# A change to a kernel

A Trainium2 kernel in raw Bass for eight cores. Each change is traced through the code before it is run; then its result is given, and at the end why.

## The inputs

From the reference program:

~~~python
kernel_name = 'mk_recurrent_d1_jaxref_1024_2bf1dd'
~~~

The reference program's inputs, by name, type and shape, before any split over the cores:

~~~text
L0_attn_u: float32 [8, 4096, 1024]
L0_attn_in_proj_w: float32 [4240, 1024]
L0_attn_conv_w: float32 [2176, 4]
L0_attn_conv_b: float32 [2176]
L0_attn_conv_w_bw: float32 [2176, 4]
L0_attn_conv_b_bw: float32 [2176]
L0_attn_dt_bias: float32 [16]
L0_attn_dt_bias_bw: float32 [16]
L0_attn_A_log: float32 [16]
L0_attn_A_b_log: float32 [16]
L0_attn_D: float32 [16]
L0_attn_D_b: float32 [16]
L0_attn_norm_w: float32 [2048]
L0_attn_out_proj_w: float32 [1024, 2048]
L0_ffn_weight: float32 [1024, 1024]
L0_ffn_bias: float32 [1024]
~~~

## The kernel

This version passes the check below. Parts that the changes do not touch are left out, as marked.

~~~python
import numpy as np
import ml_dtypes
from contextlib import ExitStack
import concourse.bass as bass
import concourse.mybir as mybir
from concourse.bass_utils import run_bass_kernel_spmd
F32 = mybir.dt.float32
BF16 = mybir.dt.bfloat16
FP8 = mybir.dt.float8e4
I32 = mybir.dt.int32
AF = mybir.ActivationFunctionType
ALU = mybir.AluOpType
BF = ml_dtypes.bfloat16
D = 1024
L = 4096
DIN = 2048
NH = 16
G = 256
NG = L // G
Q = 128
NC = L // Q
NEG = -1.0e30
EPS = 1e-5
TINY = 1e-30
ENGINES = ("pe", "act", "dve", "pool", "sp")
class Unit:
    def __init__(self, eng, steps, after, us, land, table, slot, turn, rank):
        self.eng, self.steps, self.after = eng, steps, after
        self.us, self.land, self.table, self.slot = us, land, table, slot
        self.turn, self.rank = turn, rank
        self.value = 0
        self.waits = []
        self.seen = {}
def flat(tokens):
    for t in tokens:
        if t is None:
            continue
        if isinstance(t, (list, tuple)):
            yield from flat(t)
        else:
            yield t
class Plan:
    def __init__(self):
        self.units = []
        self.turn = 0
        self.rank = None
    def put(self, eng, steps, after, us, table=None):
        if not isinstance(steps, list):
            steps = [steps]
        rank = self.turn if self.rank is None else self.rank
        land = 0.25 if eng == "pe" else 0.12
        self.units.append(Unit(eng, steps, sorted(set(flat(after))), us, land, table, None,
                               self.turn, rank))
        return len(self.units) - 1
    def dma(self, eng, slot, step, after, kb, us=0.5, rate=180.0, lat=None):
        land = lat or 2.0 + kb / rate
        rank = self.turn if self.rank is None else self.rank
        self.units.append(Unit(eng, [step], sorted(set(flat(after))), us, land, None, slot,
                               self.turn, rank))
        return len(self.units) - 1
# ... lines 61 to 84 left out
        done = self.done = [0.0] * n
        start = self.start = [0.0] * n
        know = {e: {} for e in ENGINES}
        count = self.count = {}
        free = dict.fromkeys(ENGINES, 0.0)
        can = {e: [] for e in ENGINES}
        table = None
        phase = sorted(u.turn for u in self.units if u.table)
        order = {e: [] for e in ENGINES}
        for i, u in enumerate(self.units):
            if not left[i]:
                can[u.eng].append((i, 0.0))
        for _ in range(n):
            best = None
            for e in ENGINES:
                ready = can[e]
                if e == "act":
                    ready = [x for x in ready if not self.units[x[0]].table
                             or self.units[x[0]].turn <= phase[0]]
                if ready:
                    at = max(free[e], min(t for _, t in ready))
                    if best is None or at < best[0]:
                        best = (at, e, ready)
            at, e, ready = best
            now = [x for x in ready if x[1] <= at]
            def rank(x):
                return self.units[x[0]].rank, x[0]
            pick = min(now, key=rank)
            can[e].remove(pick)
            i = pick[0]
            u = self.units[i]
            cost = u.us
            self.settle(i, know[e], count)
            cost += (0.1 if e == "pe" else 0.06) * len(u.waits)
            if u.table is not None and u.table != table:
                cost += 1.3
                table = u.table
            start[i] = at
            free[e] = at + cost
            done[i] = at + cost + u.land
            order[e].append(i)
            if e == "act" and u.table:
                phase.remove(u.turn)
            for j in nexts[i]:
                left[j] -= 1
                if not left[j]:
                    can[self.units[j].eng].append((j, max(done[t] for t in self.units[j].after)))
        return order
    def emit(self, eng, handle, sems, queue):
        units = [self.units[i] for i in queue]
        early = [[] for _ in units]
        if eng == "pe":
            for n in range(1, len(units)):
                if len(units[n - 1].steps) > 4:
                    early[n - 1] = [w for w in units[n].waits if w[2] < units[n - 1].value]
        for n, u in enumerate(units):
            for w in u.waits:
                if not n or w not in early[n - 1]:
                    handle.wait_ge(sems[w[0]], w[1])
            for k, step in enumerate(u.steps):
                if k == len(u.steps) - (4 if u.us < 1.2 else 2):
                    for w in early[n]:
                        handle.wait_ge(sems[w[0]], w[1])
                last = step(handle)
            last.then_inc(sems[u.slot or u.eng], 16 if u.slot else 1)
class Ring:
    def __init__(self, name, bufs):
        self.name, self.bufs = name, bufs
        self.free = [[] for _ in bufs]
        self.n = 0
    def take(self):
        i = self.n % len(self.bufs)
        self.n += 1
        return i, self.bufs[i], self.free[i]
    def give(self, i, tokens):
        self.free[i] = list(flat([tokens]))
    def all_free(self):
        return list(flat(self.free))
def pe_us(cols):
    return cols / 2300.0
def act_us(n):
    return 0.18 + n * 0.00083
def dve1(n):
    return 0.16 + n * 0.00104
def dve2(n):
    return 0.16 + n * 0.00052
def dve4(n):
    return 0.16 + n * 0.00027
def pool_us(n):
    return 0.3 + n * 0.0027
def build_consts():
    c = {}
    c["c_i128"] = np.eye(128, dtype=BF)
    tt = np.arange(128)[None, :] - np.arange(128)[:, None]
    mfw = np.where(tt < 0, NEG, 0.0).astype(np.float32)
    mbw = np.where(tt > 0, NEG, 0.0).astype(np.float32)
    tri = (tt >= 0).astype(np.float32)
    c["c_tri"] = np.stack([tri, np.ascontiguousarray(tri.T)])
    c["c_onesf"] = np.ones((128, 128), np.float32)
    rh = np.zeros((2, 128, NH, 128), dtype=BF)
    for i in range(3):
        for h in range(NH):
            rh[:, i * 16 + h, h, :] = 1.0
    for d, m in enumerate((mfw, mbw)):
        rh[d, 57 - d] = NEG
        rh[d, 64:128] = np.tile(m[0:64, 0:64], (1, 2))[:, None, :]
    c["c_rh"] = rh.reshape(2, 128, NH * 128)
    lt = np.zeros((128, 2, 2, 128), dtype=BF)
    lt[57, :, 0, 64:128] = 1.0
    lt[56, :, 1, 0:64] = 1.0
    for b in range(2):
        lt[64:128, :, b, b * 64:(b + 1) * 64] = np.eye(64, dtype=BF)[:, None, :]
    c["c_lt"] = lt
    spl = np.zeros((128, 2, 2, 64), dtype=BF)
    spl[:, 0, 0, 48:51] = 1.0
    spl[:, 1, 0, 52:55] = 1.0
    c["c_spl"] = spl
    c["c_ii"] = np.tile(np.eye(64, dtype=BF), (2, 1))
    on = np.zeros((128, 128), dtype=BF)
    on[0:3, :] = 1.0
    c["c_on3"] = on
    return c
def record(nc, dr, A, PS):
    P = Plan()
    put, dma = P.put, P.dma
    ar = A("ar", [128, 8 * 2320 + 8 * 2048], BF16)
    WX = 0
    WZ = 8 * 2320
    cd = A("cd", [128, 72, 64], BF16)
    ii = A("ii", [128, 64], BF16)
    i128 = A("i128", [128, 128], BF16)
    tri = A("tri", [128, 128], F32)
    onesf = A("onesf", [128, 128], F32)
    on3 = A("on3", [128, 128], BF16)
    ddiag = A("ddiag", [128, NH, 128], BF16)
    dvt = A("dvt", [128, NH], F32)
    cwt = A("cwt", [128, 72], F32)
    cbt = A("cbt", [128, 18], F32)
    dbt = A("dbt", [128, 32], F32)
    nega = A("nega", [128, 32], F32)
    nwt = A("nwt", [128, 16], F32)
    cst = A("cst", [128, 4], F32)
    stats = A("stats", [128, NC, 4], F32)
    dtall = A("dtall", [128, NC, NH], F32)
    ub = [A(f"u{i}", [128, D], F32) for i in range(2)]
    bns = A("bns", [128, 2, 12], F32)
    xn = A("xn", [128, D], BF16)
    xt = [A(f"xt{i}", [128, 8, G], BF16) for i in range(2)]
    stg = [A(f"stg{i}", [128, 4, 264], BF16) for i in range(5)]
    sbc = [A(f"sbc{i}", [128, 1, 264], BF16) for i in range(2)]
    cvx = [A(f"cvx{i}", [128, 4, G], BF16) for i in range(2)]
    cvb = [A(f"cvb{i}", [128, 2, G], BF16) for i in range(2)]
    xtm = [A(f"xtm{i}", [128, NH, 2, 128], BF16) for i in range(2)]
    btm = [A(f"btm{i}", [128, 2, 128], BF16) for i in range(2)]
    szb = [A(f"sz{i}", [128, DIN], BF16) for i in range(2)]
    eb = [A(f"e{i}", [128, 1024], BF16) for i in range(3)]
    gcb = [A("gc", [128, 1024], BF16)]
    gb = [A("g", [128, 2, 1024], BF16)]
    bwb = [A(f"bw{i}", [128, 1024], BF16) for i in range(2)]
    stt = [A(f"st{i}", [128, 1024], BF16) for i in range(2)]
    stmp = A("stmp", [128, 1024], F32)
    yzb = [A(f"yz{i}", [128, DIN], BF16) for i in range(3)]
    sq = A("sq", [128, 1024], BF16)
    rhb = [A("rh", [128, DIN], BF16)]
    lts = [A(f"lts{i}", [128, 2, 2, 128], BF16) for i in range(2)]
    ltt = [A("ltt", [128, 2, 128], BF16)]
    spl = [A("spl", [128, 2, 2, 64], BF16)]
    cbm = [A(f"cbm{i}", [128, G], BF16) for i in range(2)]
    dec = [A(f"dec{i}", [128, 8], F32) for i in range(2)]
    sm = [A(f"sm{i}", [128, 10, 32], F32) for i in range(2)]
    wb = [A(f"w{i}", [128, 32], BF16) for i in range(2)]
    rr = [A(f"rr{i}", [128, 5], F32) for i in range(2)]
    qs = [A("qs", [128, 3, 32], F32)]
    v8 = A("v8", [128, D], FP8)
    ost = [A("ost", [128, 512], F32)]
    fbs = A("fbs", [128, 8], F32)
    fbh = A("fbh", [128, 3, 8], BF16)
    xd2 = A("xd2", [128, DIN], BF16)
    xdn = xd2[:, 0:D]
    xdt = [xd2[:, D:DIN].rearrange("p (k t) -> p k t", k=8)]
    ps = PS("ps", [128, 4096], F32)
    WF = 0
    yt_o = 8192
    yb_o = yt_o + 2 * 2048
    fb_o = yb_o + 2048
    gf_o = fb_o + 1024
    WO = WZ
    PJ = Ring("pj", [ps[:, 0:512], ps[:, 512:1024]])
    CV = Ring("cv", [ps[:, 1024:2048]])
    SC = Ring("sc", [ps[:, 2048:3072], ps[:, 3072:4096]])
    U = Ring("u", ub)
    XT = Ring("xt", xt)
    STG = Ring("stg", stg)
    SBC = Ring("sbc", sbc)
    CVX = Ring("cvx", cvx)
    CVB = Ring("cvb", cvb)
    XTM = Ring("xtm", xtm)
    BTM = Ring("btm", btm)
    SZ = Ring("sz", szb)
    E = Ring("e", eb)
    GC = Ring("gc", gcb)
    GB = Ring("g", gb)
    BW = Ring("bw", bwb)
    ST = Ring("st", stt)
    YZ = Ring("yz", yzb[:2])
    UM = Ring("um", [yzb[2][:].bitcast(F32)])
    RH = Ring("rh", rhb)
    LTT = Ring("ltt", ltt)
    LTS = Ring("lts", lts)
    SPL = Ring("spl", spl)
    CBM = Ring("cbm", cbm)
    DEC = Ring("dec", dec)
    SMS = Ring("sms", sm)
    W = Ring("w", wb)
    RR = Ring("rr", rr)
    QS = Ring("qs", qs)
    XDN = Ring("xdn", [xdn])
    XDT = Ring("xdt", xdt)
    XN = Ring("xn", [xn])
    SQ = Ring("sq", [sq])
    STMP = Ring("stmp", [stmp])
    SCR = Ring("scr", [dr["scr"][i] for i in range(3)])
    def mm(out, lhsT, rhs, start, stop):
        return lambda e: e.matmul(out, lhsT, rhs, start=start, stop=stop)
    def act(out, in_, func, bias=None, scale=None, accum=None):
        kw = {}
        if bias is not None:
            kw["bias"] = bias
        if scale is not None:
            kw["scale"] = scale
        if accum is not None:
            kw["accum_out"] = accum
        return lambda e: e.activation(out, in_, func, **kw)
    def tt(out, a, b, op):
        return lambda e: e.tensor_tensor(out, a, b, op=op)
    def ts(out, a, s1, op0, s2=None, op1=None):
        if op1 is None:
            return lambda e: e.tensor_scalar(out, a, s1, None, op0=op0)
        return lambda e: e.tensor_scalar(out, a, s1, s2, op0=op0, op1=op1)
    def stt_(out, a, s, b, op0, op1):
        return lambda e: e.scalar_tensor_tensor(out, a, s, b, op0=op0, op1=op1)
    def cp(out, a):
        return lambda e: e.tensor_copy(out, a)
    def go(out, in_, **kw):
        return lambda e: e.dma_start(out=out, in_=in_, **kw)
    t_u0 = []
    for i in range(2):
        t_u0.append(dma("sp", f"u{i}", go(ub[i][:], dr["u"][L - (i + 1) * Q:L - i * Q, :]), [], 512,
                        lat=6.0 + 2 * i))
    k_ii = dma("sp", "k0", go(ii[:], dr["c_ii"]), [], 16, lat=8.0)
    k_cw = dma("sp", "k5", go(cwt[:], dr["cw"][1]), [], 36, lat=9.0)
    k_al = dma("sp", "k8", go(nega[:], dr["alog"][1]), [], 16, lat=10.0)
    k_dtb = dma("sp", "k7", go(dbt[:], dr["dtb"][1]), [], 16, lat=12.0)
    k_tri = dma("sp", "k1", go(tri[:], dr["c_tri"][1]), [], 64, lat=14.0)
    k_onf = dma("sp", "k2", go(onesf[:], dr["c_onesf"]), [], 64, lat=16.0)
    k_cb = dma("sp", "k6", go(cbt[:], dr["cb"][1]), [], 9, lat=18.0)
    k_spl = dma("sp", "k12", go(spl[0][:], dr["c_spl"]), [], 128, lat=20.0)
    SPL.free = [[k_spl]]
    c0 = put("dve", lambda e: e.memset(cst[:, 0:1], EPS), [], 0.1)
    c1 = put("dve", lambda e: e.memset(cst[:, 1:2], 1.0), [], 0.1)
    c2 = put("dve", lambda e: e.memset(cst[:, 2:3], TINY), [], 0.1)
    k_cst = [c0, c1, c2]
    epsb, oneb, tinyb = cst[:, 0:1], cst[:, 1:2], cst[:, 2:3]
    wxb = [ar[:, WX + b * 2048:WX + (b + 1) * 2048].rearrange("p (k m) -> p k m", k=8)
           for b in range(9)]
    wxb[8] = ar[:, WX + 8 * 2048:WX + 8 * 2048 + 1024].rearrange("p (k m) -> p k m", k=8)
    wdt = ar[:, WX + 9 * 2048:WX + 9 * 2048 + 128].rearrange("p (k m) -> p k m", k=8)
    wzb = [ar[:, WZ + b * 4096:WZ + (b + 1) * 4096].rearrange("p (k m) -> p k m", k=8)
           for b in range(4)]
    k_wdt = dma("pool", "wdt", go(wdt, dr["wdt"]), [], 64, us=1.0, lat=8.0)
    k_wx = [None] * 9
    for n, b in enumerate((8, 0, 1, 2, 3, 4, 5, 6, 7)):
        k_wx[b] = dma("pool", f"wx{b}", go(wxb[b], dr["wx"][b] if b < 8 else dr["wbc"]), [t_u0[0]],
                      1024, us=0.6,
                      lat=4.0 + 3.4 * n)
    k_i = dma("sp", "k4", go(i128[:], dr["c_i128"]), [k_wx[2]], 32, lat=6.0)
    k_dv = dma("sp", "k9", go(dvt[:], dr["dvec"][1]), [k_wx[2]], 8, lat=7.0)
    k_rh = dma("sp", "k110", go(rhb[0][:], dr["c_rh"][1]), [k_wx[4]], 512, lat=9.0)
    RH.free = [[k_rh]]
    for i in range(2):
        LTS.free[i] = [dma("sp", f"k16{i}", go(lts[i][:], dr["c_lt"]), [k_wx[4]], 128, lat=9.0)]
    k_wz = []
    for b in range(4):
        k_wz.append(dma("pool", f"wz{b}", go(wzb[b], dr["wz"][b]), [k_wx[7 - 2 * (b == 0)], k_wz[b - 1:b]],
                        2048, us=0.6, lat=9.5))
    k_on3 = dma("sp", "k3", go(on3[:], dr["c_on3"]), [k_wz[3]], 32)
    k_nw = dma("sp", "k10", go(nwt[:], dr["normw"]), [k_wz[3]], 8)
    k_fb = dma("sp", "k13", go(fbs[:], dr["fb"].rearrange("o (p j) -> (o p) j", p=128)), [k_wz[3]], 4)
    tok = k_fb
    P.rank = 3
    for i in range(3):
        c_ = put("dve", cp(fbh[:, i, :], fbs[:]), [tok], 0.19)
        if i < 2:
            tok = put("dve", tt(fbs[:], fbs[:], fbh[:, i, :], ALU.subtract), [c_], 0.19)
    k_fbd = dma("sp", "k14", go(dr["fbd"].rearrange("i (p j) -> p i j", p=128), fbh[:]), [c_], 6)
    P.rank = None
    def conv_weights(k_cw, after):
        out = []
        for j in range(6):
            sl = slice(j * 12, (j + 1) * 12)
            out.append(put("dve", tt(
                cd[:, sl, :], ii[:].unsqueeze(1).broadcast_to([128, 12, 64]),
                cwt[:, sl].unsqueeze(2).broadcast_to([128, 12, 64]), ALU.mult),
                [k_ii, k_cw, after], dve1(768)))
        return out
    def head_params(k_al, k_dv, after, after_dd):
        a = put("act", act(nega[:], nega[:], AF.Exp), [k_al, after], 0.3, table="exp")
        b = put("dve", ts(nega[:], nega[:], -1.0, ALU.mult), [a], 0.19)
        P.rank = P.turn + 1.5
        dd = put("dve", tt(
            ddiag[:], i128[:].unsqueeze(1).broadcast_to([128, NH, 128]),
            dvt[:].unsqueeze(2).broadcast_to([128, NH, 128]), ALU.mult),
            [k_i, k_dv, after_dd], dve1(2048))
        P.rank = None
        return b, dd
    t_cd = conv_weights(k_cw, [])
    t_nega, t_dd = head_params(k_al, k_dv, [], [])
    t_par = {"cd": t_cd, "cb": k_cb, "dtb": k_dtb, "nega": t_nega, "dd": t_dd, "tri": k_tri}
    def layer_norm(ci, xt_i, xt_buf, xt_free):
        ui, u, ufree = U.take()
        if ci >= NC - 2:
            t_u = t_u0[NC - 1 - ci]
        else:
            t_u = dma("sp", f"u{ui}", go(u[:], dr["u"][ci * Q:(ci + 1) * Q, :]), [ufree], 512)
        bn = bns[:, ui, :]
        a = put("dve", lambda e: e.bn_stats(bn[:, 0:6], u[:, 0:512]), [t_u], dve1(512))
        b = put("dve", lambda e: e.bn_stats(bn[:, 6:12], u[:, 512:1024]), [t_u], dve1(512))
        c = put("dve", lambda e: e.bn_aggr(stats[:, ci, 0:2], bn), [a, b], 0.21)
        d = put("act", act(stats[:, ci, 2:3], stats[:, ci, 1:2], AF.Ln, bias=epsb),
                [c, k_cst], 0.3, table="exp")
        f = put("act", act(stats[:, ci, 2:3], stats[:, ci, 2:3], AF.Exp, scale=-0.5), [d], 0.3,
                table="exp")
        xi, x, xfree = XN.take()
# ... lines 418 to 425 left out
    def ffn_input(ci, ui, u, t_x, t_m, t_r):
        k = put("pool", ts(u[:], u[:], stats[:, ci, 0:1], ALU.subtract), [t_m, t_x], pool_us(700))
        x, i, t_v, t = quantize(u, [k, t_r], ci)
        U.give(ui, [t_v])
        di, d, dfree = XDT.take()
        h = dma("sp", f"xd{di}", go(d[:], x[:].rearrange("p (k f) -> p k f", k=8),
                                   transpose=True), [t, dfree], 256, us=1.2, rate=100.0)
        XDN.give(i, [h])
        s = dma("sp", f"xds{di}", go(dr["sp_xd"][ci], d[:]), [h], 256)
        XDT.give(di, [s])
        return s
# ... lines 437 to 501 left out
    class Scan:
        def __init__(self, c, dc, cg, xm, bm, z, par, anchor):
            self.c, self.dc, self.cg, self.xg, self.bg = c, dc, cg, xm, bm
            self.z, self.par, self.anchor = z, par, anchor
            self.es, self.ds, self.ys, self.gates, self.sqs, self.ms = [], [], [], [], [], []
# ... lines 507 to 553 left out
        def outputs(self, hf):
# ... lines 555 to 564 left out
            for a in range(4):
                for j in range(2):
                    h = hf * 8 + 2 * a + j
                    steps.append(mm(sp[:, j * 512 + a * 128:j * 512 + (a + 1) * 128],
                                    e[:, (2 * a + j) * 128:(2 * a + j + 1) * 128],
                                    xg[:, h, c, :], a == 0, False))
            p2 = put("pe", steps, [t_e, self.cg["t_x"], sfree], 0.46)
            E.give(ei, [p2])
            steps = []
            for a in range(4):
                for j in range(2):
                    pr = hf * 4 + a
                    steps.append(mm(sp[:, j * 512 + a * 128:j * 512 + (a + 1) * 128],
                                    self.cf[j * 64:(j + 1) * 64, pr * 128:(pr + 1) * 128],
                                    st[j * 64:(j + 1) * 64, pr * 128:(pr + 1) * 128],
                                    False, a == 3))
            p3 = put("pe", steps, [p2, self.v0, self.st[1]], 0.23)
            self.ys.append(p3)
# ... lines 583 to 589 left out
            qi, sqb, qfree = SQ.take()
            a3 = put("act", act(sqb[:], yz[:, half], AF.Square, scale=DIN ** -0.5,
                                accum=rr_[:, hf:hf + 1]),
                     [v3, qfree, self.rr_free], act_us(1024) + 0.2)
# ... lines 594 to 636 left out
    def scan_pair(a, b):
        a.factors()
        a.weights(0)
        a.weights(1)
        b.weights(0)
        a.outputs(0)
        b.weights(1)
        a.outputs(1)
        a.carry()
        a.norm()
        b.factors()
        b.outputs(0)
        b.outputs(1)
        b.carry()
        b.norm()
# ... lines 652 to 712 left out
    def start_state():
        i, buf, free = ST.take()
        t = put("pool", lambda e: e.memset(buf[:], 0.0), [free], 1.0)
        state["i"], state["buf"], state["tok"] = i, buf, t
# ... lines 717 to 720 left out
    def ffn_weight_tile(m):
        mi, u, mfree = UM.take()
        t_u = dma("sp", "um", go(u, dr["fwt"][m * Q:(m + 1) * Q, :]), [mfree], 512)
        x, i, t_v, t = quantize(u, [t_u], None)
        UM.give(mi, [t_v])
        di, d, dfree = XDT.take()
        h = dma("sp", f"xd{di}", go(d[:], x[:].rearrange("p (k f) -> p k f", k=8),
                                   transpose=True), [t, dfree], 256, us=1.2, rate=100.0)
        XDN.give(i, [h])
        s = dma("sp", f"xds{di}", go(dr["wf"][m], d[:]), [h], 256)
        XDT.give(di, [s])
        wf_stores.append(s)
    v8r = Ring("v8", [v8])
    def quantize(src, toks, ci):
        qi, q, qfree = QS.take()
        mx, sc, s64 = [q[:, j, :] for j in range(3)]
        rq = mx
        s3 = src[:].rearrange("p (b f) -> p b f", b=32)
# ... lines 739 to 741 left out
        if ci is None:
            b = put("dve", ts(sc, mx, 1.0 / 7.5, ALU.mult, 1e-30, ALU.max), [a], 0.19)
        else:
            b0 = put("dve", ts(sc, mx, stats[:, ci, 2:3], ALU.mult), [a], 0.19)
            b = put("dve", ts(sc, sc, 1.0 / 7.5, ALU.mult, 1e-30, ALU.max), [b0], 0.19)
        c = put("dve", lambda e: e.reciprocal(rq, sc), [b], 0.35)
        if ci is None:
            d = put("dve", ts(rq, rq, 2.0 ** -6, ALU.mult), [c], 0.19)
        else:
            d = put("dve", ts(rq, rq, stats[:, ci, 2:3], ALU.mult, 2.0 ** -6, ALU.mult), [c], 0.19)
        f = put("dve", ts(s64, sc, 64.0, ALU.mult), [b], 0.19)
        vi, v, vfree = v8r.take()
        g = put("dve", lambda e: e.tensor_tensor(
            v[:].rearrange("p (b f) -> p b f", b=32), s3,
            rq.unsqueeze(2).broadcast_to([128, 32, 32]), op=ALU.mult, saturate=False),
            [d, vfree], dve1(1024))
        xi, x, xfree = XDN.take()
# ... lines 759 to 767 left out
    def a_norm(g):
        xi, xt_, xfree = XT.take()
        hs = [layer_norm(2 * g + c, xi, xt_, xfree) for c in (1, 0)]
        last_a["ln"] = [x[1] for x in hs]
        return {"xt": (xi, xt_, [x[0] for x in hs], []), "um": [x[2] for x in hs],
                "xd": []}
# ... lines 774 to 814 left out
                    for k in range(8):
                        steps.append(mm(pj[:, j * G:(j + 1) * G],
                                        wxb[b][:, k, j * 128:(j + 1) * 128], xt_[:, k, :],
                                        k == 0, k == 7))
                p = put("pe", steps, [t_xt, k_wx[b], pfree], pe_us(16 * G))
                xt_use.append(p)
                a = put("act", act(qb[:, 2 * i:2 * i + 2, 0:G],
                                   pj.rearrange("p (j t) -> p j t", j=2), AF.Copy), [p, qfree],
                        act_us(512))
                PJ.give(pi, [a])
                evs.append(a)
            if g == NG - 1:
                t_h = put("pool", lambda e, qb=qb: e.memset(qb[:, :, G:G + 3], 0.0), [qfree], 0.2)
            else:
                hqi, hb, ht, hk = halo[q]
                t_h = put("pool", cp(qb[:, :, G:G + 3], hb[:, :, 0:3]), [ht, qfree], 0.2)
                STG.give(hqi, [hk, t_h])
            s = dma("sp", f"sxs{qi}", go(dr["sp_x"][:, q * 4:(q + 1) * 4, g * G:(g + 1) * G],
                                         qb[:, :, 0:G]), [evs], 256)
            quarters.append((qb, [evs, t_h]))
            q_keep.append((qi, s))
            halo[q] = (qi, qb, evs, None)
            sp_x.append(s)
        halo["bc"] = (si, sb_, t_sb, None)
        last_a["wx"] = list(xt_use)
        spill[g] = {"x": sp_x, "bc": sp_bc, "z": {}, "y": {}, "xd": fr["xd"]}
        fr.update(quarters=quarters, bc=bc, q_keep=q_keep, z={})
    def a_conv(g, fr):
        xm, bm = XTM.take(), BTM.take()
        cg = conv_group(1, t_par, fr["quarters"], fr["bc"], xm, bm)
        for q in range(4):
            halo[q] = halo[q][:3] + ([cg["q_used"][q], fr["q_keep"][q][1]],)
        halo["bc"] = halo["bc"][:3] + ([cg["bc_used"], spill[g]["bc"]],)
        last_a["cd"] = cg["q_used"], cg["bc_used"], cg["t_cvb"]
        fr.update(xm=xm, bm=bm, cg=cg)
    def a_z(g, fr, c):
        xi, xt_, t_xt, xt_use = fr["xt"]
        zi, z, zfree = SZ.take()
        evs = []
        for nq in range(4):
            pi, pj, pfree = PJ.take()
            steps = [mm(pj, xt_[:, k, c * Q:(c + 1) * Q], wzb[nq][:, k, :], k == 0, k == 7)
                     for k in range(8)]
            p = put("pe", steps, [t_xt[1 - c], k_wz[nq], pfree], pe_us(8 * 512))
            xt_use.append(p)
            a = put("act", act(z[:, nq * 512:(nq + 1) * 512], pj, AF.Silu), [p, zfree],
                    act_us(512), table="silu")
            PJ.give(pi, [a])
            evs.append(a)
        s = dma("sp", f"szs{zi}", go(dr["sp_z"][2 * g + c], z[:]), [evs], 512)
        spill[g]["z"][c] = s
        fr["z"][c] = (zi, z, evs, s)
        if c == 0:
            XT.give(xi, xt_use)
        last_a["wz"] = list(xt_use)
    def free_group(fr, scans):
        dc, cg, xm, bm = fr["dc"], fr["cg"], fr["xm"], fr["bm"]
        XTM.give(xm[0], [[s_.p4, s_.ys] for s_ in scans])
        BTM.give(bm[0], [s_.x0 for s_ in scans])
        CVB.give(cg["cvb_i"], [[s_.ys for s_ in scans], cg["t_bt"], cg["t_cb"]])
        CBM.give(cg["cb_i"], [s_.ms for s_ in scans])
        LTS.give(dc["lt_i"], [s_.ds for s_ in scans])
        W.give(dc["w_i"], [s_.x0 for s_ in scans])
        RH.give(dc["rh"][0], [s_.ds for s_ in scans])
        GB.give(dc["g"][0], [s_.uses for s_ in scans])
    def a_scan(g, fr):
        scans = [Scan(c, fr["dc"], fr["cg"], fr["xm"][1], fr["bm"][1], fr["z"][c][1:3], t_par, 0)
                 for c in (1, 0)]
        scan_pair(*scans)
        for sc in scans:
            zi, z, evs, s = fr["z"][sc.c]
            SZ.give(zi, [sc.gates, s])
            t = dma("sp", f"sys{sc.yz_i}", go(dr["sp_y"][2 * g + sc.c], sc.yz[:]), [sc.tok], 512)
            YZ.give(sc.yz_i, [t])
            spill[g]["y"][sc.c] = t
        return scans
    def a_ffn_inputs(g, fr):
        for x in fr["um"]:
            fr["xd"].append(ffn_input(*x))
    fr = {NG - 1: a_norm(NG - 1)}
    P.turn = 1
    a_ffn_inputs(NG - 1, fr[NG - 1])
    P.turn = 0
    a_decays(NG - 1, fr[NG - 1])
    a_front(NG - 1, fr[NG - 1])
    P.turn = 1
    a_conv(NG - 1, fr[NG - 1])
    P.turn = 0
    fr[NG - 2] = a_norm(NG - 2)
    P.turn, P.rank = 2, 0.5
    a_front(NG - 2, fr[NG - 2])
    P.turn, P.rank = 1, None
    for c in (1, 0):
        a_z(NG - 1, fr[NG - 1], c)
    a_ffn_inputs(NG - 2, fr[NG - 2])
    for g in range(NG - 1, -1, -1):
        i = NG - g
        P.turn = 2 * i
        scans = a_scan(g, fr[g])
        free_group(fr[g], scans)
        dc = fr[g]["dc"]
        last_a["scan"] = scans
        if g:
            P.rank = P.turn - 0.5
            a_decays(g - 1, fr[g - 1])
            P.rank = None
            if g < NG - 1:
                a_front(g - 1, fr[g - 1])
        if g > 1:
            fr[g - 2] = a_norm(g - 2)
        P.turn = 2 * i + 1
        if g > 1:
            a_ffn_inputs(g - 2, fr[g - 2])
        if g:
            a_conv(g - 1, fr[g - 1])
            for c in (1, 0):
                a_z(g - 1, fr[g - 1], c)
        if 2 <= i <= 9:
            ffn_weight_tile(i - 2)
        if g == NG - 4:
            for b in range(4):
                wo_casts.append(dma("pool", f"wo{b}", go(dr["wob"][:, b * 4:(b + 1) * 4, :],
                                                         dr["wo"][:, b * 4:(b + 1) * 4, :]),
                                    [k_wz, scans[0].p4, wo_casts[b - 1:b]], 2048, us=1.0,
                                    rate=130.0))
    P.turn = 2 * NG
    for q in range(4):
        STG.give(halo[q][0], [halo[q][3]])
    SBC.give(halo["bc"][0], [halo["bc"][3]])
    YZ.bufs.append(yzb[2])
    YZ.free.append(UM.free[0])
    YZ.n = 2 * NG
    old = last_a["wx"]
    done_dt = [dc["t_w"], dc["t_lt"]]
    k_cw2 = dma("sp", "k5", go(cwt[:], dr["cw"][0]), [t_cd], 36)
    k_cb2 = dma("sp", "k6", go(cbt[:], dr["cb"][0]), [last_a["cd"], t_par["cb"], CV.all_free()], 9)
    k_dtb2 = dma("sp", "k7", go(dbt[:], dr["dtb"][0]), [done_dt], 16)
    k_al2 = dma("sp", "k8", go(nega[:], dr["alog"][0]), [done_dt], 16)
    k_dv2 = dma("sp", "k9", go(dvt[:], dr["dvec"][0]), [t_dd], 8)
    k_tri2 = dma("sp", "k1", go(tri[:], dr["c_tri"][0]), [done_dt], 64)
    k_rh2 = dma("sp", "k110", go(rhb[0][56:128, :], dr["c_rh"][0, 56:128, :]), [RH.free], 288)
    RH.free = [[k_rh2]]
    wfv = ar[:, WF:WF + 8192].rearrange("p (m k f) -> p m k f", m=8, k=8)
    k_wf = dma("sp", "wfl", go(wfv, dr["wf"].rearrange("m p k f -> p m k f")),
               [old, wf_stores], 2048)
    t_cd2 = conv_weights(k_cw2, [last_a["cd"]])
    t_nega2, t_dd2 = head_params(k_al2, k_dv2, [done_dt],
                                 [e[2] for s_ in last_a["scan"] for e in s_.es])
    t_par = {"cd": t_cd2, "cb": k_cb2, "dtb": k_dtb2, "nega": t_nega2, "dd": t_dd2,
             "tri": k_tri2}
    fbt = ar[:, fb_o:fb_o + 1024]
    z_fb = put("pool", lambda e: e.memset(fbt, 0.0), [old], 0.9)
    k_fbt = dma("sp", "k15", go(fbt[0:3, :], dr["fbd"]), [k_fbd, z_fb], 6)
    start_state()
    YT = Ring("yt", [ar[:, yt_o + i * 2048:yt_o + (i + 1) * 2048].rearrange(
        "p (k t) -> p k t", k=16) for i in range(2)])
    YB = Ring("yb", [ar[:, yb_o + i * 2048:yb_o + (i + 1) * 2048] for i in range(1)])
    GF = Ring("gf", [ar[:, gf_o + i * 1024:gf_o + (i + 1) * 1024] for i in range(2)])
    for r in (YT, YB, GF):
        for i in range(len(r.bufs)):
            r.free[i] = [last_a["wx"]]
    XD = Ring("xdl", [xt[i // 2][:].rearrange("p k t -> p (k t)")[
        :, i % 2 * 1024:(i % 2 + 1) * 1024].rearrange("p (k t) -> p k t", k=8) for i in range(4)])
    XD.free = [XT.free[i // 2] for i in range(4)]
    ost.append(ar[:, gf_o + 2048:gf_o + 3072].bitcast(F32))
    OS = Ring("ost", ost)
    OS.free[1] = [last_a["wx"]]
    U.bufs.append(xd2[:].bitcast(F32))
    U.free.append(list(flat([XDN.free[0], XDT.free[0]])))
    U.n = 0
    outs = []
    def ffn_chunk(ci):
        di, xd_, dfree = XD.take()
        h = dma("sp", f"xdl{di}", go(xd_, dr["sp_xd"][ci]),
                [dfree, spill[ci // 2]["xd"][1 - ci % 2]], 256)
        gi, gf, gfree = GF.take()
        evs, ps_ = [], []
        for nh in range(2):
            pi, pj, pfree = PJ.take()
            steps = [mm(pj, xd_[:, k, :], wfv[:, nh * 4:(nh + 1) * 4, k, :], k == 0, False)
                     for k in range(8)]
            steps.append(mm(pj, on3[:], fbt[:, nh * 512:(nh + 1) * 512], False, True))
            p = put("pe", steps, [h, k_wf, k_fbt, k_on3, pfree], pe_us(9 * 512))
            ps_.append(p)
            a = put("act", act(gf[:, nh * 512:(nh + 1) * 512], pj, AF.Silu), [p, gfree],
                    act_us(512), table="silu")
            PJ.give(pi, [a])
            evs.append(a)
        XD.give(di, ps_)
        return {"g": (gi, gf, evs)}
    def b_front(g):
        t0 = g * G
        lo = 3 if g == 0 else 0
        si, sb_, sfree = SBC.take()
        t_sb = dma("sp", f"sbl{si}", go(sb_[:, 0, 1 + lo:G + 4],
                                       dr["sp_bc"][:, t0 - 3 + lo:t0 + G]),
                   [sfree, spill[g]["bc"], spill[max(g - 1, 0)]["bc"]], 64)
        tb = [t_sb]
        if g == 0:
            tb.append(put("pool", lambda e: e.memset(sb_[:, :, 0:4], 0.0), [sfree], 0.2))
        bc = (si, sb_, tb)
        quarters, qi_ = [], []
        for q in range(4):
            qi, qb, qfree = STG.take()
            t = dma("sp", f"sxl{qi}", go(qb[:, :, 1 + lo:G + 4],
                                        dr["sp_x"][:, q * 4:(q + 1) * 4, t0 - 3 + lo:t0 + G]),
                    [qfree, spill[g]["x"][q], spill[max(g - 1, 0)]["x"][q]], 256)
            tq = [t]
            if g == 0:
                tq.append(put("pool", lambda e, qb=qb: e.memset(qb[:, :, 0:4], 0.0), [qfree], 0.2))
            quarters.append((qb, tq))
            qi_.append(qi)
        xm, bm = XTM.take(), BTM.take()
        cg = conv_group(0, t_par, quarters, bc, xm, bm)
        for q in range(4):
            STG.give(qi_[q], [cg["q_used"][q]])
        SBC.give(si, [cg["bc_used"]])
        return {"xm": xm, "bm": bm, "cg": cg, "loads": [t_sb, [t[0] for _, t in quarters]]}
    def b_scan(g, fr):
        scans = []
        for c in range(2):
            zi, z, zfree = SZ.take()
            t_z = dma("sp", f"szl{zi}", go(z[:], dr["sp_z"][2 * g + c]), [zfree, spill[g]["z"][c]],
                      512)
            sc = Scan(c, fr["dc"], fr["cg"], fr["xm"][1], fr["bm"][1], (z, [t_z]), t_par, Q - 1)
            sc.z_i = zi
            scans.append(sc)
        scan_pair(*scans)
        for sc in scans:
            SZ.give(sc.z_i, [sc.gates])
            bi, yb, bfree = YB.take()
            t_yb = dma("sp", f"ybl{bi}", go(yb, dr["sp_y"][2 * g + sc.c]),
                       [bfree, spill[g]["y"][sc.c]], 512)
            yz = sc.yz
            v = put("dve", tt(yz[:], yz[:], yb, ALU.add), [sc.tok, t_yb], dve2(2048))
            YB.give(bi, [v])
            yi, yt, yfree = YT.take()
            t_yt = dma("sp", f"yt{yi}", go(yt, yz[:].rearrange("p (k f) -> p k f", k=16),
                                          transpose=True), [v, yfree], 512, us=2.4, rate=150.0)
            YZ.give(sc.yz_i, [t_yt])
            sc.yt = yi, yt, t_yt
        return scans
    def b_out(g, sc, ff, c):
        ci = 2 * g + c
        yi, yt, t_yt = sc.yt
        ui, u, ufree = U.take()
        t_u = dma("sp", f"u{ui}", go(u[:], dr["u"][ci * Q:(ci + 1) * Q, :]), [ufree], 512)
        gi, gf, t_g = ff["g"]
        us_, mu, pp = [], [], []
        for nh in range(2):
            hs_ = slice(nh * 512, (nh + 1) * 512)
            pi, pj, pfree = PO.take()
            p = None
            for kk in range(0, 16, 8):
                steps = [mm(pj, yt[:, k, :], wov[:, k, hs_], k == 0, k == 15)
                         for k in range(kk, kk + 8)]
                p = put("pe", steps, [t_yt, t_wo, pfree, p], pe_us(8 * 512))
            pp.append(p)
            oi, o, ofree = OS.take()
            m = put("dve", tt(o[:, 0:512], pj, gf[:, hs_], ALU.mult), [p, t_g, ofree], dve1(512))
            PO.give(pi, [m])
            mu.append(m)
            v = put("pool", tt(u[:, hs_], u[:, hs_], o[:, 0:512], ALU.add), [m, t_u],
                    pool_us(512))
            OS.give(oi, [v])
            us_.append(v)
        t_o = dma("sp", f"os{ui}", go(dr["out"][ci * Q:(ci + 1) * Q, :], u[:]), us_, 512)
        YT.give(yi, pp)
        U.give(ui, [t_o])
        GF.give(gi, mu)
    PO = Ring("po", [ps[:, 0:512]])
    PF = Ring("pf", [ps[:, 512:1024]])
    PO.free, PF.free = [PJ.free[0]], [PJ.free[1]]
    PJ.bufs, PJ.free, PJ.n = PF.bufs, PF.free, 0
    base = P.turn
    P.rank = base - 0.5
    dcs = {0: decays(0, None, t_par, None)}
    P.rank = None
    P.turn = base + 1
    front = b_front(0)
    wov = ar[:, WO:WO + 16384].rearrange("p (k m) -> p k m", k=16)
    t_wo = []
    k_wo = []
    for b in range(4):
        k_wo.append(dma("sp", f"wol{b}", go(
            wov[:, b * 4:(b + 1) * 4, :], dr["wob"][:, b * 4:(b + 1) * 4, :]),
            [last_a["wz"], wo_casts, front["loads"], k_wo[b - 1:b]], 1024, lat=6.5))
        for k in range(b * 4, b * 4 + 4):
            w_ = wov[:, k, :]
            if k % 2:
                t_wo.append(put("act", act(w_, w_, AF.Copy, scale=nwt[:, k:k + 1]),
                                [k_wo[b], k_nw], act_us(1024)))
            else:
                t_wo.append(put("dve", ts(w_, w_, nwt[:, k:k + 1], ALU.mult), [k_wo[b], k_nw],
                                dve4(1024)))
    late = []
    for g in range(NG):
        P.turn = base + 2 * g + 2
        front["dc"] = dcs[g]
        scans = b_scan(g, front)
        free_group(front, scans)
        if g < NG - 1:
            P.rank = P.turn - 0.5
            dcs[g + 1] = decays(g + 1, None, t_par, None)
            P.rank = None
        if g:
            for c in range(2):
                b_out(g - 1, old_scans[c], ffs[c], c)
        old_scans = scans
        P.turn += 1
        if g < NG - 1:
            front = b_front(g + 1)
        ffs = [ffn_chunk(2 * g + c) for c in range(2)]
    for c in range(2):
        b_out(NG - 1, old_scans[c], ffs[c], c)
    return P
def build_nc():
    nc = bass.Bass("TRN2", target_bir_lowering=False)
    dr = {}
    def dram(name, shape, dt, kind):
        dr[name] = nc.dram_tensor(name, shape, dt, kind=kind).ap()
    for name, shape in [("u", [L, D]), ("wx", [8, 128, 8, 256]), ("wbc", [128, 8, 128]), ("wdt", [128, 8, 16]),
                        ("wz", [4, 128, 8, 512]), ("wo", [128, 16, D]), ("fwt", [D, D]),
                        ("fb", [1, D]), ("cw", [2, 128, 72]), ("cb", [2, 128, 18]),
                        ("dtb", [2, 128, 32]), ("alog", [2, 128, 32]), ("dvec", [2, 128, 16]),
                        ("normw", [128, 16]), ("c_tri", [2, 128, 128]),
                        ("c_onesf", [128, 128])]:
        dram(name, shape, F32, "ExternalInput")
    for name, shape in [("c_i128", [128, 128]), ("c_ii", [128, 64]),
                        ("c_rh", [2, 128, DIN]), ("c_lt", [128, 2, 2, 128]),
                        ("c_spl", [128, 2, 2, 64]), ("c_on3", [128, 128])]:
        dram(name, shape, BF16, "ExternalInput")
    dram("out", [L, D], F32, "ExternalOutput")
    for name, shape in [("sp_x", [128, NH, L]), ("sp_bc", [128, L]), ("sp_z", [NC, 128, DIN]),
                        ("sp_y", [NC, 128, DIN]), ("scr", [3, 2, 64, 128]),
                        ("wf", [8, 128, 8, 128]), ("sp_xd", [NC, 128, 8, 128]), ("fbd", [3, D]),
                        ("wob", [128, 16, D])]:
        dram(name, shape, BF16, "Internal")
    def A(name, shape, dt):
        return nc.sbuf_tensor(name, shape, dt).__enter__()
    def PS(name, shape, dt):
        return nc.psum_tensor(name, shape, dt).__enter__()
    plan = record(nc, dr, A, PS)
    order = plan.queues()
    count = plan.count
    with ExitStack() as st:
        sems = {n: st.enter_context(nc.semaphore("s_" + n)) for n in count}
        block = st.enter_context(nc.Block())
        @block.sync
        def _(eng):
            plan.emit("sp", eng, sems, order["sp"])
            for name, value in count.items():
                eng.wait_ge(sems[name], value)
        @block.scalar
        def _(eng):
            plan.emit("act", eng, sems, order["act"])
        @block.vector
        def _(eng):
            plan.emit("dve", eng, sems, order["dve"])
        @block.tensor
        def _(eng):
            plan.emit("pe", eng, sems, order["pe"])
        @block.gpsimd
        def _(eng):
            plan.emit("pool", eng, sems, order["pool"])
    return nc
def both(a, b, shape):
    return np.ascontiguousarray(np.stack([np.broadcast_to(x, shape) for x in (a, b)]))
def lay_out(inputs):
    f = {k: np.asarray(v, np.float32) for k, v in inputs.items()}
    w = f["L0_attn_in_proj_w"]
    out = {}
    wt = w.T.reshape(8, 128, -1).transpose(1, 0, 2)
    zt, xt = wt[:, :, 0:2048], wt[:, :, 2048:4096]
    bt, ct, dt = wt[:, :, 4096:4160], wt[:, :, 4160:4224], wt[:, :, 4224:4240]
    xt = xt.reshape(128, 8, 8, 2, 2, 64).copy()
    xt[:, :, :, 1] = xt[:, :, :, 1, ::-1]
    out["wx"] = xt.reshape(128, 8, 8, 256).transpose(2, 0, 1, 3)
    out["wbc"] = np.concatenate([bt, ct], axis=2)
    out["wdt"] = dt
    out["wz"] = zt.reshape(128, 8, 4, 512).transpose(2, 0, 1, 3)
    out["wo"] = f["L0_attn_out_proj_w"].T.reshape(16, 128, D).transpose(1, 0, 2)
    out["fwt"] = f["L0_ffn_weight"]
    out["fb"] = f["L0_ffn_bias"][None, :]
    out["normw"] = f["L0_attn_norm_w"].reshape(16, 128).T
    def tiles(x):
        x = x.reshape(x.shape[0], -1)
        x = np.concatenate([x[0:2112], x[2048:2112], x[2112:2176], x[2112:2176]])
        return x.reshape(18, 128, -1)
    def rows(x):
        return x.transpose(1, 0, 2).reshape(128, -1)
    def swapped(x):
        x = x.reshape(9, 2, 2, 64, -1).copy()
        x[:, 1] = x[:, 1, ::-1]
        return x.reshape(18, 128, -1)
    out["cw"] = np.stack([rows(swapped(tiles(f[k])))
                          for k in ("L0_attn_conv_w", "L0_attn_conv_w_bw")])
    out["cb"] = np.stack([rows(tiles(f["L0_attn_conv_b"])), rows(tiles(f["L0_attn_conv_b_bw"]))])
    out["dtb"] = both(np.tile(f["L0_attn_dt_bias"], 2), np.tile(f["L0_attn_dt_bias_bw"], 2),
                      (128, 32))
    out["alog"] = both(np.tile(f["L0_attn_A_log"], 2), np.tile(f["L0_attn_A_b_log"], 2), (128, 32))
    out["dvec"] = both(f["L0_attn_D"], f["L0_attn_D_b"], (128, 16))
    return {k: np.ascontiguousarray(v) for k, v in out.items()}
def kernel(**inputs):
    nc = build_nc()
    base = lay_out(inputs)
    base.update(build_consts())
    u = np.ascontiguousarray(np.asarray(inputs["L0_attn_u"], np.float32))
    in_maps = []
    for b in range(8):
        m = dict(base)
        m["u"] = u[b]
        in_maps.append(m)
    res = run_bass_kernel_spmd(nc, in_maps, core_ids=list(range(8)))
    return np.stack([res.results[b]["out"] for b in range(8)])
~~~

## The check

Each version is built for the chip and then run in the instruction-level simulator with its race detector on. The run must end, and the outputs must be finite and agree with the reference within bounds. A version can fail by a data race, a semaphore race, a deadlock, NaN or inf, wrong values, a read of memory that it has not written, or a refusal by the build. The simulator fills memory that was never written with NaN and refuses most reads of bytes that still belong to an earlier tile.

## Change 1, to the kernel above

~~~diff
--- before.py
+++ after.py
@@ -237,8 +237,8 @@
     xtm = [A(f"xtm{i}", [128, NH, 2, 128], BF16) for i in range(2)]
     btm = [A(f"btm{i}", [128, 2, 128], BF16) for i in range(2)]
     szb = [A(f"sz{i}", [128, DIN], BF16) for i in range(2)]
-    eb = [A(f"e{i}", [128, 1024], BF16) for i in range(3)]
-    gcb = [A("gc", [128, 1024], BF16)]
+    eb = [A(f"e{i}", [128, 1024], BF16) for i in range(4)]
+    gcb = [A(f"gc{i}", [128, 1024], BF16) for i in range(2)]
     gb = [A("g", [128, 2, 1024], BF16)]
     bwb = [A(f"bw{i}", [128, 1024], BF16) for i in range(2)]
     stt = [A(f"st{i}", [128, 1024], BF16) for i in range(2)]
@@ -259,6 +259,7 @@
     ost = [A("ost", [128, 512], F32)]
     fbs = A("fbs", [128, 8], F32)
     fbh = A("fbh", [128, 3, 8], BF16)
+    ybb = A("yb", [128, DIN], BF16)
     xd2 = A("xd2", [128, DIN], BF16)
     xdn = xd2[:, 0:D]
     xdt = [xd2[:, D:DIN].rearrange("p (k t) -> p k t", k=8)]
@@ -968,7 +969,7 @@
     start_state()
     YT = Ring("yt", [ar[:, yt_o + i * 2048:yt_o + (i + 1) * 2048].rearrange(
         "p (k t) -> p k t", k=16) for i in range(2)])
-    YB = Ring("yb", [ar[:, yb_o + i * 2048:yb_o + (i + 1) * 2048] for i in range(1)])
+    YB = Ring("yb", [ar[:, yb_o:yb_o + 2048], ybb[:]])
     GF = Ring("gf", [ar[:, gf_o + i * 1024:gf_o + (i + 1) * 1024] for i in range(2)])
     for r in (YT, YB, GF):
         for i in range(len(r.bufs)):
@@ -1129,7 +1130,7 @@
         b_out(NG - 1, old_scans[c], ffs[c], c)
     return P
 def build_nc():
-    nc = bass.Bass("TRN2", target_bir_lowering=False)
+    nc = bass.Bass("TRN2", target_bir_lowering=False, dynamic_dma_scratch_size=8192)
     dr = {}
     def dram(name, shape, dt, kind):
         dr[name] = nc.dram_tensor(name, shape, dt, kind=kind).ap()
~~~

### Trace

1. The diff, hunk by hunk.
- Hunk 1: `eb` grows from 3 to 4 tiles of [128, 1024] BF16 (ring `E`); `gcb` from 1 to 2 (ring `GC`), named `gc0`, `gc1`.
- Hunk 2: new SBUF tensor `ybb`, named "yb", [128, 2048] BF16.
- Hunk 3: ring `YB` gets two slots, `ar[:, yb_o:yb_o + 2048]` and `ybb[:]`; `bi` takes 0 and 1, so semaphore `ybl1` joins `ybl0`.
- Hunk 4: `dynamic_dma_scratch_size=8192` is passed to `bass.Bass`.

2. Does SBUF still hold everything? Bytes per partition in the passing version:
- `ar` (18560+16384)×2 = 69888; `cd` 9216; `ii` 128; `i128` 256; `tri` 512; `onesf` 512; `on3` 256; `ddiag` 4096. Sum 84864.
- `dvt` 64, `cwt` 288, `cbt` 72, `dbt` 128, `nega` 128, `nwt` 64, `cst` 16, `stats` 512, `dtall` 2048: 3320. Running 88184.
- `ub` 8192, `bns` 96, `xn` 2048, `xt` 8192, `stg` 5×2112 = 10560, `sbc` 1056, `cvx` 4096, `cvb` 2048: 36288. Running 124472.
- `xtm` 16384, `btm` 1024, `szb` 8192, `eb` 6144, `gc` 2048, `g` 4096, `bwb` 4096, `stt` 4096, `stmp` 4096: 50176. Running 174648.
- `yzb` 12288, `sq` 2048, `rh` 4096, `lts` 2048, `ltt` 512, `spl` 512, `cbm` 1024, `dec` 64, `sm` 2560, `wb` 128, `rr` 40, `qs` 384: 25704. Running 200352.
- `v8` 1024, `ost` 2048, `fbs` 32, `fbh` 48, `xd2` 4096: 7248. Total 207600.

The change adds 2048 + 2048 + 4096 = 8192, giving 215792. The Trainium skill, "SBUF — State Buffer", gives 224 KiB (229376) active per partition, less a 16 KiB descriptor scratch: about 208 KiB. With the scratch at 8192 the limit is about 216 KiB, and about 5,200 bytes stay spare. The passing version had about 5,200 spare, so the margin for any padding is the same. The fit depends on hunk 4, since 215792 exceeds the about 208 KiB left with the 16 KiB scratch.

3. Is `ybb` written before it is read? In `b_scan`, `YB.take()` alternates: g=0 gives bi=0 for c=0 and bi=1 for c=1; g=7 (takes 14, 15) and g=15 (takes 30, 31) do likewise. The load `go(yb, dr["sp_y"][2 * g + sc.c])` fills all [128, 2048] BF16 elements. The only read, `tt(yz[:], yz[:], yb, ALU.add)`, lists `[sc.tok, t_yb]`. Both inputs are SBUF and start at partition 0, which is legal on the vector engine.

4. Can a reload overwrite a slot still being read? Take 3 (g=1, c=1) gets `bfree` = the add of take 1, set by `YB.give(bi, [v])`, and the DMA lists `[bfree, spill[g]["y"][sc.c]]`. The first use of slot 0 waits on `r.free[i] = [last_a["wx"]]`, whose loop `range(len(r.bufs))` now covers both slots. `ybb` aliases nothing, so that wait is merely extra for slot 1.

5. Does the new semaphore have two DMAs in flight? The Trainium skill, "DMA: Bandwidth & Descriptors", warns that two in-flight DMAs on one semaphore can meet a wait early. The name is `f"ybl{bi}"`, one per slot. On `ybl1`, load n brings 16n (16 at g=0, 256 at g=15); load n+1 waits on add n, which waited on 16n. The `sems` dict is built from `count`, and the final `eng.wait_ge(sems[name], value)` loop includes it. One semaphore more is small against the 256 on the core, of which some are reserved.

6. Was any order carried only by the single `YB` slot? Previously load c=1 waited on add c=0. The add's other accesses are `yz`, ordered by `sc.tok` and then `t_yt` listing `[v, yfree]`; `YZ.give(sc.yz_i, [t_yt])` guards reuse. The source `sp_y` is guarded by its spill token. No other buffer relied on the lost edge.

7. Do four `E` slots break reuse? `E.give(ei, [p2])` hands back per index after the reading matmuls. `scan_pair` calls `weights` four times; at `b.weights(0)` three are outstanding, and `a.outputs(0)` gives one back before `b.weights(1)`. If each call takes one slot, a pair now uses slots 0–3, each given back before the next pair takes it. A take then waits on the reader four takes back instead of three, which is its own slot's last reader.

8. The `take` sites of `E` and `GC`, the `GC.give` calls and `settle` lie in left-out lines. The printed `Ring.take` returns `self.free[i]` for `self.n % len(self.bufs)`, so it is size-neutral. No semaphore or printed index names `gc`.

9. Does the halved scratch stall the gpsimd DMAs? The Trainium skill, "Debugging Trainium Hangs", lists descriptor overflow of the carveout on the Pool queue as a hang cause. The pool DMAs are casts with contiguous rows: `wdt` 128 rows of 512 bytes source, `wx` 128 rows of 8 KiB (4 KiB for `wx8`), `wz` and `wo` 128 rows of 16 KiB. `wz` is chained by `k_wz[b - 1:b]` and `wo` by `wo_casts[b - 1:b]`, one at a time. The nine `wx` loads wait only on `t_u0[0]` and can be queued together, the heaviest case. The ring capacity in descriptors is not given, so overflow remains possible but does not follow from the printed lines.

10. Weighing. No certain fault appears. Space fits with an unchanged margin of about 5,200 bytes. The riskiest new access is the reload of `ybb`, closed by `[bfree, spill[g]["y"][sc.c]]` and `YB.give(bi, [v])`. The residual risks are the smaller descriptor scratch, then an order loosened by the deeper `E` and `GC` rings. The version is expected to pass.

Verdict before the run: it passes the check (chance of passing: 80 in 100).

### Result

The version failed with a data race.

~~~text
RaceCondition: Single-core race (core 0)
WRITE(ar) without proper synchronization with prior op READ(ar) which is PE instruction #8396, but this WRITE is only synchronized with PE instructions through #8386. The current op is SDMA packets on HWDGE queue of SP (qSPDynamicHW) engines 0,1,2,3,4,5,6,7,8,9,10,11,12,13,14,15 (#561 on engine 0).
Prior Instruction I-16981 :  PE Matmult out=[dt.float32@ps_set:[[4096, 128], [1, 512]]] in=[dt.bfloat16@ar_set+19072:[[34944, 128], [1, 512]], dt.bfloat16@ar_set+10240:[[34944, 128], [1, 128]]] start_tensor_calc=True stop_tensor_calc=False tile_size=(128, 128) tile_position=(0, 0) 
Current Instruction I-1158 :  SP DmaTransposeAnt out=[dt.bfloat16@ar_set+10240:[[34944, 128], [128, 16], [1, 128]]] in=[dt.bfloat16@yz2_set:[[2048, 128], [1, 2048]]] tile_src_rows=16 tile_src_cols=128  update:S[s_yt1]+=16
~~~

## Trying a fix

The transpose on `yt1` writes `ar` from element 10240, slot 1 of `YT`, while PE matmul #8396 still reads it; SP is synchronized with PE only through #8386. Weights at 19072 = `WO` + 512 make #8396 the opening matmul of `nh` = 1 in `b_out(g - 1, ...)`. `b_scan(g)` calls `YT.take()` before that `b_out` is recorded and calls `YT.give(yi, pp)`, so `yfree` names the readers of g - 2. Only the vector queue, with `v` behind the `mu` products, likely ordered the two. The second slot in the `YB` line drops the c = 0 add's hold on the c = 1 load, so `v` likely moved ahead. Step 6 missed this. One repair records the transposes after `b_out(g - 1, ...)`; four `YT` slots need 8192 bytes more against about 5,200 spare. The other printed rings give before reuse.

~~~diff
--- before.py
+++ after.py
@@ -1050,7 +1050,12 @@
             v = put("dve", tt(yz[:], yz[:], yb, ALU.add), [sc.tok, t_yb], dve2(2048))
             YB.give(bi, [v])
+            sc.yz_sum = v
+        return scans
+    def b_turn(scans):
+        for sc in scans:
+            yz = sc.yz
             yi, yt, yfree = YT.take()
             t_yt = dma("sp", f"yt{yi}", go(yt, yz[:].rearrange("p (k f) -> p k f", k=16),
-                                          transpose=True), [v, yfree], 512, us=2.4, rate=150.0)
+                                          transpose=True), [sc.yz_sum, yfree], 512, us=2.4, rate=150.0)
             YZ.give(sc.yz_i, [t_yt])
             sc.yt = yi, yt, t_yt
@@ -1122,4 +1127,5 @@
             for c in range(2):
                 b_out(g - 1, old_scans[c], ffs[c], c)
+        b_turn(scans)
         old_scans = scans
         P.turn += 1
~~~

`b_turn` takes each `YT` slot after `b_out(g - 1, ...)` has given it, so the transpose lists both final PE units of that slot. `YZ.give` still precedes the next scan's take, and each queue still follows a dependency-consistent order. No buffer or semaphore is added. The remaining risk is the new schedule exposing another missing edge in left-out lines, or the deeper `E` and `GC` rings doing so; the direct edge makes passing likely. Chance of passing: 85 in 100.

The patched version passed the check.

The pass confirms that `yfree`, taken after `b_out(g - 1, ...)`, closes the race; the patched version was not run on a chip. This cures the fault, and the edges it adds are only those the slot needs: a transpose gives up starting before its slot's readers end. Recording the transposes later can also move them in the planned queues. All of change 1 stays. What tipped the plan is inferred, not shown, with `queues` partly left out; no hunk ran alone. "`yfree` names the readers of g - 2" holds from g = 2; at 0 and 1 it holds `last_a["wx"]`.

## Why change 1 failed

The rule comes from the code: `Ring.take` returns only the tokens given so far, so a give recorded after the slot's next take cannot guard that take. The passing kernel has the same lines; only its planned queue order covered them. A chip is exposed too: in the failing version no wait holds the transpose behind the matmul, which could read the next group's data.

The trace in hindsight. Step 6 drew an unproven conclusion, and likely a false one: "No other buffer relied on the lost edge." What it said of `yz` holds, but it did not follow the `YT` ring through the main loop, where `yfree` lacks the slot's latest readers.

Running g=0 and g=1 by hand shows four `YT.take()` calls on two slots before the first `YT.give(yi, pp)`. The patched version records the gives of both slots before the third take.

Step 10 listed an order loosened by the deeper `E` and `GC` rings as a residual risk, but no step followed a changed queue order through to `YT`; it named the `ybb` reload as the riskiest access, and its expectation of a pass was wrong. The sums of step 2 (207600, 215792, about 5,200 spare) and the values of step 5 recount correctly. The descriptor overflow raised in step 9 did not appear in either run.

To carry over. When a change can move units in a kernel whose waits come from tokens handed back at record time and whose queue order is planned from time estimates, run the main loop by hand for every ring, not only those the change touches. Check that each slot's give is recorded before its next take, or that another recorded edge orders the reuse. A queue order can cover a missing edge, but only for the plan that has that order.
